# A change to a kernel

A Trainium2 kernel in raw Bass. Each change is traced through the code before it is run; then its result is given, and at the end why.

## The inputs

The reference program's inputs, by name, type and shape:

~~~text
L0_attn_x: float32 [8, 1024, 512]
L0_attn_norm_g: float32 [512]
L0_attn_norm_b: float32 [512]
L0_attn_Wq: float32 [512, 1024]
L0_attn_Wkv: float32 [512, 2048]
L0_attn_q_scale: float32 [64]
L0_attn_k_scale: float32 [64]
L0_attn_null_kv: float32 [16, 4, 64]
L0_attn_Wout: float32 [1024, 512]
L0_ffn_attn_mask: bool [2048, 2048]
L0_ffn_Wg: float32 [512, 16]
L0_ffn_Wq: float32 [16, 512, 64]
L0_ffn_bq: float32 [16, 64]
L0_ffn_Wkv: float32 [16, 512, 128]
L0_ffn_bkv: float32 [16, 128]
L0_ffn_Wo: float32 [16, 64, 512]
L0_ffn_bo: float32 [512]
L0_ffn_ln_g: float32 [512]
L0_ffn_ln_b: float32 [512]
~~~

## The kernel

This version passes the check below. Parts that the changes do not touch are left out, as marked.

~~~python
from contextlib import ExitStack
import numpy as np
import concourse.bass as bass
from concourse import mybir
F32 = mybir.dt.float32
F32R = mybir.dt.float32r
F16 = mybir.dt.float16
BF16 = mybir.dt.bfloat16
I32 = mybir.dt.int32
ALU = mybir.AluOpType
ACT = mybir.ActivationFunctionType
AXX = mybir.AxisListType.X
AXXY = mybir.AxisListType.XY
RMAX = bass.bass_isa.ReduceOp.max
P = 128
NB, N, DIM, H, DH = 8, 1024, 512, 16, 64
NT = N // P
KC = DIM // P
NP = H // 2
NU = NB * NP
NV20 = 20
SL = 48
BL = SL * NP
EPS = 1e-5
XS = 64.0
WS = 1024.0
QA = 1024.0
KA = 1024.0
CS = 1024.0
AS = 2048.0
WC = 388
VS = 16384.0
NEG = -1e30
LOW = -3e38
SLOPES = [2.0 ** (-0.5 * (i + 1)) for i in range(H)]
PIECES = [(qt, c) for qt in range(NT) for c in range(1 + qt // 4)]
STEPS = [(qc, [(kt, 0)]) if kt < 4 * qc + 2 else (qc, [(kt, 0), (kt + 1, 256)]) for qc in range(2) for kt in range(4 * qc + 3)]
NS = len(STEPS)
PL_POOL = (0, 4, 7)
W_PIECE = [45, 46, 48, 57, 64, 66, 70, 74, 77, 82, 84, 91]
W_MAX = [46, 49, 52, 57, 63, 64, 69, 74, 82, 82, 84, 91]
W_SCORE = [91, 94, 100, 105, 108, 114, 118, 122, 126, 132]
W_PLOW = [97, 100, 101, 108, 115, 116, 122, 128, 133, 135]
W_VALUE = [100, 105, 105, 115, 120, 127, 136, 136, 139, 140]
W_ON = [108, 144]
W_OTP = [112, 151]
W_OTS = [109, 150]
W_OTL = [111, 151]
W_OP = [117, 120, 139, 142, 153, 154, 163, 170]
W_ADD = [115, 121, 141, 146, 158, 158, 163, 177]
W_PROJ = [z for z in [-1, 7, 12, 23, 28, 32, 40, 43] for k in range(KC)]
W_KV = [2, 7, 13, 23, 29, 34, 41, 44]
W_VL = [3, 10, 15, 23, 27, 35, 42, 46]
W_STRIP = [29, 42]
W_SQ = [10, 27, 42, 48]
W_SS = [13, 23, 39, 49]
W_POW = [18, 30, 47, 53]
W_TP = [36, 45, 56, 69]
W_HI = [24, 35, 52, 58]
W_LO = [27, 39, 56, 65]
W_ROWS = [50, 94]
W_SHIFT = [69, 91]
W_CTP = [75, 99]
W_NX = [73, 95]
W_NL = [76, 102]
W_NTP = [87, 108]
W_NT = [87, 108]
W_XA = [-98, -94, -90, -86, -82, -78, -74, -70]
W_STAT = [-94, -90, -86, -82, -78, -74, -70, -66]
W_XB = [-60, -49, -37, -36, -23, -13, -11, 8]
W_XF = [-49, -47, -32, -28, -13, 1, 12, 21]
W_XH = [-44, -41, -28, -15, -12, 4, 14, 22]
W_XL = [-36, -36, -26, -8, -5, 9, 29, 34]
W_XTP = [-33, -30, -22, 4, 10, 20, 22, 41]
W_SMALL = [-63, -60, -58, -57, -53]
W_VSC = [-27]
W_BASE = [74, 85, 98, 103, 107, 125, 136, 152]
W_BN = [80, 85, 102, 113, 119, 132, 151, 167]
W_BM = [88, 93, 101, 114, 123, 140, 158, 177]
W_BA = [88, 97, 108, 122, 137, 145, 165, 184]
HOLD = [4.6, 5.2, 7.1, -60.5, 5.5]
LATE_ACT = [0, 1, 5, 6, 9, 10, 15, 16, 18, 24, 25, 27, 32, 33, 38, 39]
LATE_DVE = [1, 2, 6, 7, 10, 11, 16, 17, 19, 25, 26, 28, 33, 34, 39, 40]
SLOTS = range(-4, SL * NU + 200)
def due(slot, when, units=NU, period=SL):
    out = []
    for i, off in enumerate(when):
        if (slot - off) % period == 0 and 0 <= (slot - off) // period < units:
            out.append(((slot - off) // period, i))
    return sorted(out)
def due_base(slot, when, first):
    out = [(0, t) for t in range(NT) if SL + 6 * t + first == slot]
    return out + [(b, t) for b, t in due(slot, when, NB, BL) if b]
def width(m):
    qc, blocks = STEPS[m]
    kt, off = blocks[-1]
    return off + 512 - P * max(kt - 4 * qc, 0)
def due_ln(slot, when):
    return [(b, i) for b, i in due(slot, when, NB, BL) if b]
def due_op(slot, when):
    return [(u, t) for u, t in due(slot, when) if u % 2]
def ring_order():
    at, before = {}, {}
    last, read = [None] * 3, [-BL] * 3
    def take(slot, *who):
        i = read.index(min(read))
        at[who], before[who] = i, last[i]
        last[i], read[i] = who, slot
    for s in SLOTS:
        for u, i in due(s, W_PIECE):
            take(s + HOLD[0], "s", u, 2 * i)
            take(s + HOLD[1], "s", u, 2 * i + 1)
        for u, t in due_op(s, W_OP):
            take(s + HOLD[2], "op", u, t)
        for u, qc in due(s, W_NTP):
            take(s + HOLD[3], "nt", u, qc)
        for u, qc in due(s, W_OTP):
            take(s + HOLD[4], "otp", u, qc)
    return at, before
def fused_block(nc, x, norm_g, norm_b, Wq, Wkv, q_scale, k_scale, null_kv, Wout, ln_g, ln_b, out):
    with ExitStack() as ctx:
        def sb(name, shape, dt):
            return ctx.enter_context(nc.sbuf_tensor(name, shape, dt))
        def mk(name):
            return ctx.enter_context(nc.semaphore(name))
        PS = ctx.enter_context(nc.psum_tensor("PS", [P, 8, 512], F32))
        SB, AV, PJ = PS[:, 0:2, :], PS[:, 2:4, 0:264], PS[:, 4, 0:WC]
        WH = sb("WH", [P, KC, NP, WC], F16)
        WL = sb("WL", [P, KC, NP, WC], F16)
        WO = sb("WO", [P, 2, NP, DIM], F16)
        XT = sb("XT", [P, 8, N], F16)
        AR = sb("AR", [P, 12880], F32)
        KQ = AR[:, 0:4096].bitcast(F16).rearrange("p (s j n) -> p s j n", s=2, j=4)
        V = AR[:, 4096:6736].bitcast(F16).rearrange("p (t j c) -> p t j c", t=NV20, j=2)
        PR = AR[:, 6736:8784].rearrange("p (s h n) -> p s h n", s=2, h=2)
        PH = AR[:, 8784:10320].bitcast(F16).rearrange("p (s h n) -> p s h n", s=3, h=2)
        PL = AR[:, 10320:11856].bitcast(F16).rearrange("p (s h n) -> p s h n", s=3, h=2)
        CT = AR[:, 11856:12880].bitcast(F16).rearrange("p (s n) -> p s n", s=2)
        KH, QH, KL, QL = 0, 1, 2, 3
        ACC = sb("ACC", [P, NT, DIM], F32)
        OTF = sb("OT", [P, 2, N], F32)
        OTH = OTF[:, 0, :].bitcast(F16).rearrange("p (j n) -> p j n", j=2)
        OTL = OTF[:, 1, :].bitcast(F16).rearrange("p (j n) -> p j n", j=2)
        OTOK = sb("OTOK", [P, 4, P], F32)
        DS = sb("DS", [P, N], BF16)
        STF = sb("STR", [P, 2 * N], F32)
        ST = STF[:, :].bitcast(BF16).rearrange("p (s h n) -> p s h n", s=2, h=2)
        BQR = sb("BQR", [P, NP, 132], BF16)
        LG = sb("LG", [P, DIM], F32)
        LB = sb("LB", [P, DIM], F32)
        XW = sb("XW", [P, 2, DIM], F32)
        XB = sb("XB", [P, DIM], F32)
        XHL = sb("XHL", [P, 2, 8, P], F16)
        QKB = sb("QKB", [P, 3, 2, 264], F32)
        QKH = QKB[:, :, :, :].rearrange("p i t c -> p (i t c)").bitcast(F16).rearrange("p (i t c) -> p i t c", i=3, t=2)
        SQ2 = sb("SQ", [P, 2, 512], F32)
        SQ = SQ2[:, 0, :]
        CTK = sb("CTK", [P, 2, 4, P], F16)
        AL = sb("AL", [P, 8, P], F16)
        W2R = sb("W2R", [P, DH], F32)
        IDF = sb("IDF", [P, P], F32)
        IDH = sb("IDH", [P, P], F16)
        IDB = sb("IDB", [P, P], BF16)
        TRI = sb("TRI", [P, P], BF16)
        ONB = sb("ONB", [P, P], BF16)
        CB = sb("CB", [P, 4, H], F32)
        NBM = sb("NBM", [P, NT, H, 2], BF16)
        NB3 = sb("NB3", [P, 2, H, 2], F32)
        VNT = sb("VNT", [P, NP, 264], F16)
        PNX = sb("PNX", [P, 2, P], F16)
        PNT = sb("PNT", [P, 2, 2, P], F16)
        PN = sb("PN", [P, 4, 4], F32)
        NSC = sb("NSC", [P, 2, NT, 4], F32)
        MX = sb("MX", [P, 2, 4, 2, 4], F32)
        MM = sb("MM", [P, 8], F32)
        SS = sb("SS", [P, 2, 8], F32)
        RN = sb("RN", [P, 2, 8], F32)
        CL = sb("CL", [P, 2, NT, 4], F32)
        HALF = sb("HALF", [P, 8], F32)
        TWO = sb("TWO", [P, 8], F32)
        RL = sb("RL", [P, 2, 4], F32)
        BN = sb("BN", [P, 6], F32)
        MV = sb("MV", [P, 2, NT, 2], F32)
        RX = sb("RX", [P, 2, 5, NT], F32)
        VSC = sb("VSC", [P, 2, 2, NT], F32)
        BCB = OTF[:, 1, 0:512].rearrange("p (k c) -> p k c", k=KC)
        QS = OTF[:, 1, 512:640].rearrange("p (a c) -> p a c", a=2)
        ONE = OTF[0:8, 1, 640:768]
        GC = OTF[:, 1, 768:772]
        BC = OTF[:, 1, 772:776]
        AM = OTF[:, 1, 776:792]
        GS = OTF[:, 1, 792:796]
        DG = OTF[0:8, 1, 796:804]
        M8 = OTF[0:8, 1, 804:805]
        MSK = sb("MSK", [P, 16], F32)
        BQN = sb("BQN", [P, 2, NP, 4], F32)
        SLP = sb("SLP", [P, 1], F32)
        SLV = sb("SLV", [P, H], F32)
        SLG = sb("SLG", [P, H], F32)
        SC = sb("SC", [P, 16], F32)
        SIG, ISIG = SC[:, 2:3], SC[:, 3:4]
        ISQ, ISO = SC[:, 10:11], SC[:, 12:13]
# ... lines 203 to 209 left out
        WOS = AR[:, 6736:10832].rearrange("p (j n) -> p j n", j=8)
        WLF = WL[:, :, :, :].rearrange("p a b c -> p (a b c)").bitcast(F32)
        IOI = WLF[:, 5120:5184].bitcast(I32)
        IOF = WLF[:, 5184:5248]
        W2 = SQ[:, 400:464]
        WQT = WLF[:, 0:4096].rearrange("p (j n) -> p j n", j=NP)
        VST = STF[:, :].rearrange("p (j q c) -> p j q c", j=NP, c=64)
        HV = VST.rearrange("p j q c -> p q j c")
        VNF = VNT[:, :, :].rearrange("p j (q c) -> p j q c", c=66)
        NK = SQ[0:32, 0:128]
        NV = SQ[0:32, 128:192]
        NKT = SQ[:, 192:224].rearrange("p (j h n) -> p j h n", j=NP, h=2)
        RNK = SQ[0:32, 224:226]
        WNF = SQ[:, 256:384].rearrange("p (k j c) -> p k j c", k=KC, c=4)
        QM = SQ[:, 384:400].rearrange("p (a k) -> p a k", k=KC)
        BQA = OTOK[:, :, :]
        BQB = XB[:, :].rearrange("p (j c) -> p j c", c=128)
        DI = OTF[:, 0, :].bitcast(I32)
        ALF = OTF[:, 0, :]
        ALR = AL[:, :, :].rearrange("p j k -> p (j k)")
        def wq(j):
            if j < 2:
                return WQ0[:, :, 128 * j:128 * j + 128]
            if j < 6:
                return WQ1[:, :, 128 * j - 256:128 * j - 128]
            return WQ2[:, :, 128 * j - 768:128 * j - 640]
        LATE = [(z, j0, j1, off, k) for z, j0, j1, off in ((WK1, 2, 8, 0), (WV1, 2, 8, 260), (WQ1, 2, 6, 128), (WQ2, 6, 8, 128))
                for k in range(KC)]
        def late(i):
            z, j0, j1, off, k = LATE[i]
            scale = GS[:, k:k + 1] if off == 128 else AM[:, 1:2]
            src = z[:, k, :].rearrange("p (j c) -> p j c", c=128)
            return src, scale, WH[:, k, j0:j1, off:off + 128], WL[:, k, j0:j1, off:off + 128]
        BIAS = [(BQA[:, 0:2, :], BQR[:, 0:2, 0:128]), (BQN[:, 0, :, :], BQR[:, :, 128:132]),
# ... lines 244 to 247 left out
        s_pc, s_dc, s_sc, s_msk, s_bqp, s_slp, s_ala = (mk("s_" + z) for z in ("pc", "dc", "sc", "msk", "bqp", "slp", "ala"))
        s_id, s_io, s_sig, s_slv, s_ald = (mk("s_" + z) for z in ("id", "io", "sig", "slv", "ald"))
# ... lines 250 to 260 left out
        s_proj, s_kvev, s_vl, s_sq, s_ss, s_rn = (mk("s_" + z) for z in ("proj", "kvev", "vl", "sq", "ss", "rn"))
        s_nsc, s_t1, s_hi, s_lo = (mk("s_" + z) for z in ("nsc", "t1", "hi", "lo"))
        s_kq = [mk(f"s_kq{g}") for g in range(4)]
        s_str, s_s, s_mx, s_m, s_cz, s_c = (mk("s_" + z) for z in ("str", "s", "mx", "m", "cz", "c"))
        s_na, s_nx, s_nh, s_nl = (mk("s_" + z) for z in ("na", "nx", "nh", "nl"))
        s_ntp, s_nt, s_st, s_p, s_ph, s_pl, s_plp = (mk("s_" + z) for z in ("ntp", "nt", "st", "p", "ph", "pl", "plp"))
        s_av, s_o, s_rl, s_on = (mk("s_" + z) for z in ("av", "o", "rl", "on"))
        s_otp, s_ot, s_otl, s_op, s_add = (mk("s_" + z) for z in ("otp", "ot", "otl", "op", "add"))
        s_base, s_bn, s_wo, s_wop, s_vsc = (mk("s_" + z) for z in ("base", "bn", "wo", "wop", "vsc"))
        s_out = [mk(f"s_out{t}") for t in range(NT)]
        BANK, BEFORE = ring_order()
        def rb(*who):
            return PS[:, 5 + BANK[who], :]
        def bank_free(e, *who):
            if BEFORE[who] is None:
                return
            what, u, i = BEFORE[who]
            if what == "s":
                e.wait_ge(s_mx, 24 * u + i + 1)
            elif what == "op":
                e.wait_ge(s_add, NT * (u // 2) + i + 1)
            elif what == "nt":
                e.wait_ge(s_nt, 2 * (2 * u + i) + 2)
            else:
                e.wait_ge(s_otl, 2 * u + i + 1)
        class Once:
            def __init__(self, e):
                self.e = e
                self.met = {}
            def wait_ge(self, sem, value):
                if self.met.get(id(sem), 0) < value:
                    self.met[id(sem)] = value
                    self.e.wait_ge(sem, value)
        def chain(e, sem):
            n = [0]
            def step(ins):
                n[0] += 1
                ins.then_inc(sem, 1)
                e.wait_ge(sem, n[0])
            return step
        def pl_done(e, n):
            if n < 0:
                return
            u, m = divmod(n, NS)
            before = sum(z <= m for z in PL_POOL)
            if m in PL_POOL:
                e.wait_ge(s_plp, len(PL_POOL) * u + before)
            else:
                e.wait_ge(s_pl, (NS - len(PL_POOL)) * u + m + 1 - before)
        block = ctx.enter_context(nc.Block())
        @block.sync
        def _(e):
# ... lines 313 to 335 left out
            def turn_rows(b, t):
                w.wait_ge(s_xl, NT * b + t + 1)
                if b:
                    w.wait_ge(s_proj, (NP * b - 1) * NT + t + 1)
                e.dma_start_transpose(XT[:, :, P * t:P * t + P], XHL[:, t % 2, :, :].rearrange("p j c -> p (j c)")).then_inc(s_xt[t % 2], 16)
# ... lines 341 to 344 left out
            for s in SLOTS:
# ... lines 346 to 361 left out
                for u, qc in due(s, W_CTP):
                    w.wait_ge(s_c, 2 * u + qc + 1)
                    w.wait_ge(s_cz, 2 * (2 * u + qc) + 2)
                    if u > 1:
                        w.wait_ge(s_st, 2 * NS * (u - 1))
                    e.dma_start_transpose(CT[:, u % 2, 512 * qc:512 * qc + 512].rearrange("p (q n) -> p q n", q=4),
                                          CTK[:, qc, :, :].rearrange("p q r -> p (q r)")).then_inc(s_ct[qc], 16)
                for b, t in due_ln(s, W_XTP):
                    turn_rows(b, t)
                for u, g in due(s, W_TP):
                    i = 4 * u + g
                    if u > 1:
                        w.wait_ge(s_st, 2 * (NS * (u - 2) + (5, 7, 10, 10)[g]))
                    elif u:
                        w.wait_ge(s_spl, 24)
                    w.wait_ge(s_lo, i + 1)
                    for t in range(2):
                        c = 256 * g + P * t
# ... lines 380 to 388 left out
        def _(e):
# ... lines 390 to 401 left out
            def ln_hi(b, t):
                i = NT * b + t
                w.wait_ge(s_xf, i + 1)
                if i > 1:
                    w.wait_ge(s_xt[t % 2], 16 * (i // 2))
                e.activation(XHL[:, t % 2, 0:4, :], XW[:, t % 2, :].rearrange("p (k c) -> p k c", k=4), ACT.Copy).then_inc(s_xh, 1)
# ... lines 408 to 440 left out
            for s in SLOTS:
                for u, t in due(s, W_KV):
# ... lines 443 to 448 left out
                    if g > 2:
                        w.wait_ge(s_kq[(g - 3) % 4], 32 * ((g - 3) // 4 + 1))
                        w.wait_ge(s_nsc, g - 2)
                    e.activation(QKB[:, g % 3, t % 2, 0:260], PJ[:, 0:260], ACT.Copy).then_inc(s_kvev, 1)
                    if i >= NV20:
                        w.wait_ge(s_av, NS * ((i - NV20) // NT) + 4 + min((i - NV20) % NT, 6))
                    e.activation(V[:, i % NV20, :, 0:64], PJ[:, 260:388].rearrange("p (j c) -> p j c", j=2),
                                 ACT.Copy, scale=VSC[:, b % 2, 1, t:t + 1]).then_inc(s_kvev, 1)
                for u, g in due(s, W_HI):
                    i = 4 * u + g
                    w.wait_ge(s_t1, 2 * i + 2)
                    e.activation(QKH[:, i % 3, :, 0:256].rearrange("p t (j c) -> p t j c", c=64),
                                 SQ2[:, i % 2, :].rearrange("p (t j c) -> p t j c", t=2, c=64), ACT.Copy).then_inc(s_hi, 1)
                for u, qc in due(s, W_NT):
                    w.wait_ge(s_ntp, 2 * u + qc + 1)
                    if u:
                        w.wait_ge(s_o, 2 * (2 * (u - 1) + qc) + 2)
                    for h in range(2):
                        hs = slice(64 * h, 64 * h + 64)
                        e.activation(PNT[hs, qc, h, :], rb("nt", u, qc).bitcast(F16)[hs, 0:P], ACT.Copy).then_inc(s_nt, 1)
                for u, qc in due(s, W_OTS):
                    w.wait_ge(s_otp, 2 * u + qc + 1)
                    odd = u - 2 + (u + 1) % 2
                    if odd > 0:
                        w.wait_ge(s_op, NT * (odd // 2) + 4 * qc + 4)
                    e.activation(OTH[:, u % 2, 512 * qc:512 * qc + 512], rb("otp", u, qc)[:, :], ACT.Copy).then_inc(s_ot, 1)
                for u, m in due(s, W_SCORE):
                    n = NS * u + m
                    wide = width(m)
                    w.wait_ge(s_st, 2 * n + 2)
                    w.wait_ge(s_wo, 8)
                    pl_done(w, n - 2)
                    e.activation(PR[:, n % 2, :, 0:wide], SB[:, :, 0:wide], ACT.Exp, scale=SIG).then_inc(s_p, 1)
                    w.wait_ge(s_p, n + 1)
                    if n > 2:
                        w.wait_ge(s_av, n - 2)
                    e.activation(PH[:, n % 3, :, 0:wide], PR[:, n % 2, :, 0:wide], ACT.Copy).then_inc(s_ph, 1)
                for u, j in due(s, W_STRIP):
                    if u > 1:
# ... lines 488 to 491 left out
                    h = 2 * (u % NP) + j
                    e.activation(ST[:, u % 2, j, :], DS[:, :], ACT.Copy, scale=SLG[:, h:h + 1]).then_inc(s_str, 1)
                for u, qc in due(s, W_NX):
                    i = 2 * u + qc
# ... lines 496 to 530 left out
        def _(e):
# ... lines 532 to 538 left out
            e.tensor_copy(IOF[:, 0:40], IOI[:, 0:40]).then_inc(s_io, 1)
            pc(e.memset(STF[:, :], 0.0))
            e.memset(VNT[:, :, :], 0.0).then_inc(s_vz, 1)
            for I in (IDF, IDH):
                pc(e.memset(I[:, :], 0.0))
                ins = e.affine_select(out=I[:, :], in_=I[:, :], compare_op=ALU.not_equal, fill=1.0, base=0,
                                      pattern=[[-1, P]], channel_multiplier=1)
                if I is IDF:
                    pc(ins)
                else:
                    ins.then_inc(s_id, 1)
            pc(e.memset(HALF[:, :], -0.5))
            pc(e.memset(TWO[:, :], -2.0))
            pc(e.iota(DI, pattern=[[1, N]], base=-768, channel_multiplier=0))
# ... lines 553 to 575 left out
            def ln_small(b, part):
                R = RX[:, b % 2, :, :]
# ... lines 578 to 610 left out
            def ln_vsc(b):
                w.wait_ge(s_rx, 11 * (b + 1))
                if b > 1:
                    w.wait_ge(s_ss, 2 * 4 * NP * (b - 1))
                e.tensor_scalar(VSC[:, b % 2, 0, :], RX[:, b % 2, 3, :], SC[:, 11:12], None, ALU.mult).then_inc(s_vsc, 1)
                w.wait_ge(s_vsc, 4 * b + 1)
                e.tensor_tensor(VSC[:, b % 2, 1, :], VSC[:, b % 2, 0, :], TWO[:, :], ALU.pow).then_inc(s_vsc, 1)
                w.wait_ge(s_vsc, 4 * b + 2)
                e.tensor_scalar(CL[:, b % 2, :, 0:2], VSC[:, b % 2, 1, :].rearrange("p (t a) -> p t a", a=1).to_broadcast([P, NT, 2]),
                                1e-24 / (KA * KA), None, ALU.mult).then_inc(s_vsc, 1)
                w.wait_ge(s_vsc, 4 * b + 3)
                e.tensor_scalar(VSC[:, b % 2, 1, :], VSC[:, b % 2, 0, :], SC[:, 13:14], None, ALU.mult).then_inc(s_vsc, 1)
            def ln_lo(b, t):
                i = NT * b + t
                w.wait_ge(s_xh, i + 1)
                e.tensor_tensor(XHL[:, t % 2, 4:8, :], XW[:, t % 2, :].rearrange("p (k c) -> p k c", k=4), XHL[:, t % 2, 0:4, :],
                                ALU.subtract).then_inc(s_xl, 1)
# ... lines 628 to 639 left out
            DJ = WLF[:, 4096:5120].bitcast(I32)
            pc(e.iota(DJ, pattern=[[1, N]], base=-896, channel_multiplier=-1))
            pc(e.tensor_copy(DS[:, :], DJ))
            e.affine_select(out=DS[:, :], in_=DS[:, :], compare_op=ALU.is_ge, fill=-1e33, base=896,
                            pattern=[[-1, N]], channel_multiplier=1).then_inc(s_ds, 1)
            e.tensor_scalar(SLG[:, :], SLV[:, :], ISIG, None, ALU.mult).then_inc(s_ds, 1)
            for t in range(NT):
# ... lines 647 to 649 left out
            w.wait_ge(s_scd, 1)
            for i, (raw, row) in enumerate(BIAS):
                if i == 2:
                    ln_vsc(0)
                    pc(e.tensor_scalar(SC[:, 15:16], SC[:, 14:15], 1e-12 / KA, None, ALU.mult))
                    pc(e.tensor_tensor(SC[:, 15:16], SC[:, 15:16], SC[:, 15:16], ALU.mult))
                    for b in range(2):
                        pc(e.tensor_scalar(CL[:, b, :, 2:4], IDF[:, 0:16].rearrange("p (t c) -> p t c", c=2), 0.0, SC[:, 15:16],
                                           ALU.mult, ALU.add))
                bq(e.tensor_scalar(raw, raw, SC[:, 14:15], None, ALU.mult))
                bq(e.tensor_copy(row, raw))
                for r in (64, 96):
                    bq(e.tensor_tensor(raw[r:P], raw[r:P], row[r:P], ALU.subtract))
# ... lines 663 to 670 left out
            for s in SLOTS:
                for u, m in due(s, W_PLOW):
                    n = NS * u + m
                    wide = width(m)
                    if m in PL_POOL:
                        w.wait_ge(s_ph, n + 1)
                        if n > 2:
                            w.wait_ge(s_av, n - 2)
                        e.tensor_tensor(PL[:, n % 3, :, 0:wide], PR[:, n % 2, :, 0:wide], PH[:, n % 3, :, 0:wide],
                                        ALU.subtract).then_inc(s_plp, 1)
                for u, g in due(s, W_SQ):
                    i = 4 * u + g
                    w.wait_ge(s_kvev, 4 * i + 3)
                    if i > 1:
                        w.wait_ge(s_ss, 2 * i - 3)
                        w.wait_ge(s_hi, i - 1)
                        w.wait_ge(s_lo, i - 1)
                    T0 = QKB[:, i % 3, :, 0:256].rearrange("p t (j c) -> p t j c", c=64)
                    e.tensor_tensor(SQ2[:, i % 2, :].rearrange("p (t j c) -> p t j c", t=2, c=64), T0, T0, ALU.mult).then_inc(s_sq, 1)
                for u, g in due(s, W_POW):
                    i = 4 * u + g
                    w.wait_ge(s_ss, 2 * i + 2)
                    if i > 1:
                        w.wait_ge(s_t1, 2 * (i - 1))
# ... lines 695 to 716 left out
                for u, qc in due(s, W_ROWS):
                    i, p = 2 * u + qc, u % NP
                    rows = CTK[:, qc, :, :].rearrange("p q (h r) -> p q h r", h=2)
                    if u:
                        old = 4 * ((u - 1) % NP)
                        w.wait_ge(s_ct[qc], 16 * u)
                        w.wait_ge(s_na, i - 1)
                        e.memset(rows[:, :, :, old:old + 4], 0.0).then_inc(s_cz, 1)
                        w.wait_ge(s_cz, 2 * i + 1)
                    else:
                        e.memset(rows[:, :, :, 60:64], 0.0).then_inc(s_cz, 1)
                    e.memset(rows[:, :, :, 4 * p + 1:4 * p + 3], AS).then_inc(s_cz, 1)
                for u, qc in due(s, W_NL):
                    i = 2 * u + qc
                    to = PNX[:, qc, :].rearrange("p (h q r) -> p q h r", h=2, q=8)[:, 0:4, :, :]
                    of = PN[:, :, :].rearrange("p q (h n) -> p q h n", n=2)
                    w.wait_ge(s_nx, i + 1)
                    if u:
                        w.wait_ge(s_ntp, i - 1)
                    e.tensor_copy(to[:, :, :, 0:2], of).then_inc(s_nh, 1)
                    e.tensor_copy(to[:, :, :, 4:6], of).then_inc(s_nh, 1)
                    w.wait_ge(s_nh, 2 * i + 2)
                    e.tensor_tensor(to[:, :, :, 2:4], of, to[:, :, :, 0:2], ALU.subtract).then_inc(s_nl, 1)
                for b, t in due_ln(s, W_XL):
                    ln_lo(b, t)
# ... lines 742 to 750 left out
                for b, t in due_base(s, W_BA, 8):
                    i = NT * b + t
                    w.wait_ge(s_lgb, 32)
                    e.tensor_tensor(XB[:, :], XB[:, :], LB[:, :], ALU.add).then_inc(s_base, 1)
                    w.wait_ge(s_base, 3 * i + 2)
                    if b == 0:
# ... lines 757 to 768 left out
        def _(e):
# ... lines 770 to 807 left out
            def ln_xf(b, t):
                w.wait_ge(s_rx, 11 * (b + 1))
                if b:
                    w.wait_ge(s_x[t % 2], 16 * (NT * (b - 1) + 4 + t // 2 + 1))
                elif t > 1:
                    w.wait_ge(s_xl, t - 1)
                e.tensor_scalar(XW[:, t % 2, :], XW[:, t % 2, :] if b else ACC[:, t, :], MV[:, b % 2, t, 0:1], RX[:, b % 2, 2, t:t + 1],
                                ALU.subtract, ALU.mult).then_inc(s_xf, 1)
# ... lines 816 to 908 left out
            for s in SLOTS:
# ... lines 910 to 922 left out
                for u, t in due(s, W_VL):
                    b, i = u // NP, NT * u + t
                    w.wait_ge(s_kvev, 2 * i + 2)
                    w.wait_ge(s_vsc, 4 * (b + 1))
                    e.scalar_tensor_tensor(
                        out=V[:, i % NV20, :, 66:130], in0=PJ[:, 260:388].rearrange("p (j c) -> p j c", j=2),
                        scalar=VSC[:, b % 2, 1, t:t + 1], in1=V[:, i % NV20, :, 0:64], op0=ALU.mult,
                        op1=ALU.subtract).then_inc(s_vl, 1)
                for u, g in due(s, W_LO):
                    i = 4 * u + g
                    w.wait_ge(s_hi, i + 1)
                    e.tensor_tensor(QKH[:, i % 3, :, 256:512], SQ2[:, i % 2, :].rearrange("p (t c) -> p t c", t=2),
                                    QKH[:, i % 3, :, 0:256], ALU.subtract).then_inc(s_lo, 1)
                for u, qc in due(s, W_ON):
                    i = 2 * u + qc
                    w.wait_ge(s_o, 2 * i + 2)
                    w.wait_ge(s_on, i)
                    e.reciprocal(RL[:, :, :], AV.rearrange("p h (q c) -> p h q c", c=66)[:, :, :, 64]).then_inc(s_rl, 1)
                    w.wait_ge(s_rl, i + 1)
                    w.wait_ge(s_otp, i)
                    e.tensor_tensor(OTOK[:, :, :].rearrange("p q (h c) -> p h q c", h=2),
                                    AV.rearrange("p h (q c) -> p h q c", c=66)[:, :, :, 0:64],
                                    RL[:, :, :].rearrange("p h (q a) -> p h q a", a=1).to_broadcast([P, 2, 4, 64]),
                                    ALU.mult).then_inc(s_on, 1)
                for u, m in due(s, W_PLOW):
                    n = NS * u + m
                    wide = width(m)
                    if m not in PL_POOL:
                        w.wait_ge(s_ph, n + 1)
                        if n > 2:
                            w.wait_ge(s_av, n - 2)
                        e.tensor_tensor(PL[:, n % 3, :, 0:wide], PR[:, n % 2, :, 0:wide], PH[:, n % 3, :, 0:wide],
                                        ALU.subtract).then_inc(s_pl, 1)
                for u, qc in due(s, W_SHIFT):
                    i, p = 2 * u + qc, u % NP
# ... lines 958 to 960 left out
                    e.scalar_tensor_tensor(
                        out=MX[:, qc, :, :, 2:4], in0=nsc.rearrange("p q (h n) -> p q h n", n=2), scalar=8.0 * QA,
                        in1=NBM[:, 4 * qc:4 * qc + 4, 2 * p:2 * p + 2, :], op0=ALU.mult, op1=ALU.add).then_inc(s_m, 1)
                    w.wait_ge(s_nl, i)
                    e.scalar_tensor_tensor(
                        out=PN[:, :, :], in0=nsc, scalar=8.0 * QA,
                        in1=NB3[:, qc, 2 * p:2 * p + 2, :].rearrange("p (a h) n -> p a (h n)", a=1).to_broadcast([P, 4, 4]),
                        op0=ALU.mult, op1=ALU.add).then_inc(s_m, 1)
                    w.wait_ge(s_m, 3 * i + 2)
                    w.wait_ge(s_mx, 24 * u + (24 if qc else 8))
                    e.tensor_reduce(MM[:, :], MX[:, qc, :, :, :].rearrange("p q h c -> p (q h) c"), AXX, ALU.max).then_inc(s_m, 1)
                    w.wait_ge(s_m, 3 * i + 3)
                    w.wait_ge(s_cz, 2 * i + 2)
                    to = CTK[:, qc, :, 4 * p::64]
                    e.scalar_tensor_tensor(out=to, in0=MM[:, :].rearrange("p (q h) -> p q h", h=2), scalar=-1.0 / CS,
                                           in1=CB[:, :, 2 * p:2 * p + 2], op0=ALU.mult, op1=ALU.subtract).then_inc(s_c, 1)
                    w.wait_ge(s_c, i + 1)
                    e.scalar_tensor_tensor(
                        out=PN[:, :, :].rearrange("p q (h n) -> p (q h) n", n=2),
                        in0=to.rearrange("p q (h a) -> p (q h) a", a=1).to_broadcast([P, 8, 2]), scalar=CS,
                        in1=PN[:, :, :].rearrange("p q (h n) -> p (q h) n", n=2), op0=ALU.mult, op1=ALU.add).then_inc(s_na, 1)
                for u, qc in due(s, W_OTL):
                    w.wait_ge(s_ot, 2 * u + qc + 1)
                    cs = slice(512 * qc, 512 * qc + 512)
                    e.tensor_tensor(OTL[:, u % 2, cs], rb("otp", u, qc)[:, :], OTH[:, u % 2, cs], ALU.subtract).then_inc(s_otl, 1)
                for u, t in due_op(s, W_ADD):
                    b, i = u // NP, NT * (u // 2) + t
                    w.wait_ge(s_op, i + 1)
                    w.wait_ge(s_base, 3 * (NT * b + t) + 3)
                    if u % NP > 1:
                        w.wait_ge(s_add, i - NT + 1)
                    e.scalar_tensor_tensor(out=ACC[:, t, :], in0=rb("op", u, t)[:, :], scalar=ISO, in1=ACC[:, t, :],
                                           op0=ALU.mult, op1=ALU.add).then_inc(s_add, 1)
                for u, g in due(s, W_SS):
                    i = 4 * u + g
                    w.wait_ge(s_sq, i + 1)
                    if i > 1:
                        w.wait_ge(s_rn, i - 1)
                    e.tensor_reduce(SS[:, i % 2, :], SQ2[:, i % 2, :].rearrange("p (j c) -> p j c", c=64), AXX, ALU.add).then_inc(s_ss, 1)
                    w.wait_ge(s_ss, 2 * i + 1)
                    w.wait_ge(s_vsc, 4 * (u // NP + 1))
                    e.scalar_tensor_tensor(out=SS[:, i % 2, :], in0=SS[:, i % 2, :], scalar=1.0 / (KA * KA),
                                           in1=CL[:, u // NP % 2, 2 * g:2 * g + 2, :].rearrange("p t c -> p (t c)"),
                                           op0=ALU.mult, op1=ALU.max).then_inc(s_ss, 1)
                for b, t in due_ln(s, W_STAT):
                    ln_stats(b, t)
# ... lines 1007 to 1041 left out
        def _(e):
# ... lines 1043 to 1046 left out
            def null_columns(j):
                w.wait_ge(s_wqe, j + 1)
                for k in range(KC):
                    c = 32 * k + 4 * j
                    ins = e.matmul(PS[:, 2, c:c + 4], WQT[:, j, P * k:P * k + P], NKT[:, j, :, :].rearrange("p h n -> p (h n)"),
                                   start=True, stop=True)
                ins.then_inc(s_wn, 1)
            def bias(i):
                z = (WQ0, WQ1[:, :, 0:256], WQ1[:, :, 256:512], WQ2)[i]
                c = 256 * (i % 2)
                for k in range(KC):
                    ins = e.matmul(PS[:, 3 + i // 2, c:c + 256], BCB[:, k, :], z[:, k, :], start=k == 0, stop=k == KC - 1)
                if i % 2:
                    ins.then_inc(s_bq, 1)
# ... lines 1061 to 1091 left out
            def proj(u, j):
                b, p = divmod(u, NP)
                t, k = divmod(j, KC)
                i = NT * u + t
                xs = slice(P * t, P * t + P)
                if k == 0:
                    w.wait_ge(s_xt[t % 2], 16 * ((NT * b + t) // 2 + 1))
                    if u == 2:
                        w.wait_ge(s_spl, 28)
                        w.wait_ge(s_bqr, 4)
                    if i:
                        w.wait_ge(s_kvev, 2 * i)
                        w.wait_ge(s_vl, i)
                e.matmul(PJ, XT[:, k, xs], WH[:, k, p, :], start=k == 0, stop=False)
                if k == 0:
                    e.matmul(PJ[:, 128:260], ONB[:, :], BQR[:, p, :], start=False, stop=False, skip_group_check=True)
                e.matmul(PJ, XT[:, k, xs], WL[:, k, p, :], start=False, stop=False)
                ins = e.matmul(PJ, XT[:, 4 + k, xs], WH[:, k, p, :], start=False, stop=k == KC - 1)
                if k == KC - 1:
                    ins.then_inc(s_proj, 1)
            for s in SLOTS:
# ... lines 1113 to 1162 left out
                for u, m in due(s, W_VALUE):
                    qc, blocks = STEPS[m]
                    n = NS * u + m
                    w.wait_ge(s_ph, n + 1)
                    pl_done(w, n)
                    w.wait_ge(s_vl, NT * u + blocks[-1][0] + 1)
                    if blocks[0][0] == 0:
                        w.wait_ge(s_on, 2 * u + qc)
                    for kt, off in blocks:
                        rel = max(kt - 4 * qc, 0)
                        for h in range(2):
                            VV = V[:, (NT * u + kt) % NV20, h, :]
# ... lines 1175 to 1181 left out
                                               stop=False, skip_group_check=True)
                    ins.then_inc(s_av, 1)
                    if blocks[-1][0] == 4 * qc + 3:
                        w.wait_ge(s_nt, 2 * (2 * u + qc) + 2)
                        w.wait_ge(s_vn, 1)
                        for h in range(2):
                            e.matmul(AV[:, h, :], PNT[:, qc, h, :], VNT[:, u % NP, :], start=False, stop=True,
                                     skip_group_check=True).then_inc(s_o, 1)
                for u, t in due_op(s, W_OP):
                    p = u % NP
                    r = rb("op", u, t)
                    ts = slice(P * t, P * t + P)
                    bank_free(w, "op", u, t)
                    w.wait_ge(s_otl, 2 * u + t // 4 + 1)
                    w.wait_ge(s_wo, 8)
                    for j in range(2):
                        e.matmul(r[:, :], OTH[:, j, ts], WO[:, 0, p - 1 + j, :], start=j == 0, stop=False)
                        e.matmul(r[:, :], OTH[:, j, ts], WO[:, 1, p - 1 + j, :], start=False, stop=False)
                        ins = e.matmul(r[:, :], OTL[:, j, ts], WO[:, 0, p - 1 + j, :], start=False, stop=j == 1)
                    ins.then_inc(s_op, 1)
                for u, qc in due(s, W_NTP):
                    r = rb("nt", u, qc).bitcast(F16)
                    bank_free(w, "nt", u, qc)
                    w.wait_ge(s_nl, 2 * u + qc + 1)
                    e.transpose(r[:, 0:P], PNX[:, qc, :], IDH[:, :]).then_inc(s_ntp, 1)
                for u, qc in due(s, W_OTP):
                    r = rb("otp", u, qc)
                    bank_free(w, "otp", u, qc)
                    w.wait_ge(s_on, 2 * u + qc + 1)
                    for q in range(4):
                        ins = e.transpose(r[:, P * q:P * q + P], OTOK[:, q, :], IDF[:, :])
                    ins.then_inc(s_otp, 1)
                for u, j in due(s, W_PROJ):
                    proj(u, j)
_INS = ["L0_attn_x", "L0_attn_norm_g", "L0_attn_norm_b", "L0_attn_Wq", "L0_attn_Wkv", "L0_attn_q_scale",
        "L0_attn_k_scale", "L0_attn_null_kv", "L0_attn_Wout", "L0_ffn_ln_g", "L0_ffn_ln_b"]
def kernel(**inputs):
    import concourse.bacc as _bacc
    from concourse import mybir as _mybir
    from concourse.bass_utils import run_bass_kernel_spmd as _run
    nc = _bacc.Bacc("TRN2", target_bir_lowering=False, num_devices=1)
    arrays, args = {}, []
    for name in _INS:
        a = np.ascontiguousarray(inputs[name])
        arrays[f"in_{name}"] = a
        args.append(nc.dram_tensor(f"in_{name}", a.shape, _mybir.dt.from_np(a.dtype), kind="ExternalInput").ap())
    o = nc.dram_tensor("out_0", (NB, N, DIM), _mybir.dt.from_np(np.dtype("float32")), kind="ExternalOutput").ap()
# ... lines 1229 to 1232 left out
~~~

## The check

Each version is built for the chip and then run in the instruction-level simulator with its race detector on. The run must end, and the outputs must be finite and agree with the reference within bounds. A version can fail by a data race, a semaphore race, a deadlock, NaN or inf, wrong values, a read of memory that it has not written, or a refusal by the build. The simulator fills memory that was never written with NaN and refuses most reads of bytes that still belong to an earlier tile. The race detector takes semaphore waits and drains, with what follows from them, as order. Queue order serves between TensorE's matmuls and transposes, except in the row-tile case below; on another engine it does not order a compute instruction's write after an earlier compute instruction's read, whatever the distance. It also counts as data races, when nothing orders them, two engines on one PSUM bank and 32-partition quadrant, reads included; two matmuls from different row tiles of one tiling mode into one bank and quadrant; and two Pool instructions in which different Q7 cores both read or both write the same 16 partitions, the cores being counted from each operand's start partition. A wait on an engine's compute instruction covers its earlier compute instructions. Most reads of SBUF or PSUM bytes last written under another tensor's name are refused, padding included.

## Change 1, to the kernel above

~~~diff
--- before.py
+++ after.py
@@ -43,9 +43,9 @@
 W_PLOW = [97, 100, 101, 108, 115, 116, 122, 128, 133, 135]
 W_VALUE = [100, 105, 105, 115, 120, 127, 136, 136, 139, 140]
 W_ON = [108, 144]
-W_OTP = [112, 151]
 W_OTS = [109, 150]
 W_OTL = [111, 151]
+W_OTT = [112, 151]
 W_OP = [117, 120, 139, 142, 153, 154, 163, 170]
 W_ADD = [115, 121, 141, 146, 158, 158, 163, 177]
 W_PROJ = [z for z in [-1, 7, 12, 23, 28, 32, 40, 43] for k in range(KC)]
@@ -63,8 +63,7 @@
 W_CTP = [75, 99]
 W_NX = [73, 95]
 W_NL = [76, 102]
-W_NTP = [87, 108]
-W_NT = [87, 108]
+W_NTT = [80, 103]
 W_XA = [-98, -94, -90, -86, -82, -78, -74, -70]
 W_STAT = [-94, -90, -86, -82, -78, -74, -70, -66]
 W_XB = [-60, -49, -37, -36, -23, -13, -11, 8]
@@ -78,7 +77,7 @@
 W_BN = [80, 85, 102, 113, 119, 132, 151, 167]
 W_BM = [88, 93, 101, 114, 123, 140, 158, 177]
 W_BA = [88, 97, 108, 122, 137, 145, 165, 184]
-HOLD = [4.6, 5.2, 7.1, -60.5, 5.5]
+HOLD = [4.6, 5.2, 7.1]
 LATE_ACT = [0, 1, 5, 6, 9, 10, 15, 16, 18, 24, 25, 27, 32, 33, 38, 39]
 LATE_DVE = [1, 2, 6, 7, 10, 11, 16, 17, 19, 25, 26, 28, 33, 34, 39, 40]
 SLOTS = range(-4, SL * NU + 200)
@@ -112,10 +111,6 @@
             take(s + HOLD[1], "s", u, 2 * i + 1)
         for u, t in due_op(s, W_OP):
             take(s + HOLD[2], "op", u, t)
-        for u, qc in due(s, W_NTP):
-            take(s + HOLD[3], "nt", u, qc)
-        for u, qc in due(s, W_OTP):
-            take(s + HOLD[4], "otp", u, qc)
     return at, before
 def fused_block(nc, x, norm_g, norm_b, Wq, Wkv, q_scale, k_scale, null_kv, Wout, ln_g, ln_b, out):
     with ExitStack() as ctx:
@@ -139,9 +134,9 @@
         KH, QH, KL, QL = 0, 1, 2, 3
         ACC = sb("ACC", [P, NT, DIM], F32)
         OTF = sb("OT", [P, 2, N], F32)
-        OTH = OTF[:, 0, :].bitcast(F16).rearrange("p (j n) -> p j n", j=2)
-        OTL = OTF[:, 1, :].bitcast(F16).rearrange("p (j n) -> p j n", j=2)
+        OT = OTF[:, :, :].rearrange("p a n -> p (a n)").bitcast(F16).rearrange("p (u c j n) -> p u c j n", u=2, c=2, j=2)
         OTOK = sb("OTOK", [P, 4, P], F32)
+        OTK = sb("OTK", [P, 2, 4, P], F16)
         DS = sb("DS", [P, N], BF16)
         STF = sb("STR", [P, 2 * N], F32)
         ST = STF[:, :].bitcast(BF16).rearrange("p (s h n) -> p s h n", s=2, h=2)
@@ -159,7 +154,6 @@
         AL = sb("AL", [P, 8, P], F16)
         W2R = sb("W2R", [P, DH], F32)
         IDF = sb("IDF", [P, P], F32)
-        IDH = sb("IDH", [P, P], F16)
         IDB = sb("IDB", [P, P], BF16)
         TRI = sb("TRI", [P, P], BF16)
         ONB = sb("ONB", [P, P], BF16)
@@ -167,7 +161,7 @@
         NBM = sb("NBM", [P, NT, H, 2], BF16)
         NB3 = sb("NB3", [P, 2, H, 2], F32)
         VNT = sb("VNT", [P, NP, 264], F16)
-        PNX = sb("PNX", [P, 2, P], F16)
+        PNX = sb("PNX", [P, 2, 256], F16)
         PNT = sb("PNT", [P, 2, 2, P], F16)
         PN = sb("PN", [P, 4, 4], F32)
         NSC = sb("NSC", [P, 2, NT, 4], F32)
@@ -263,9 +257,11 @@
         s_kq = [mk(f"s_kq{g}") for g in range(4)]
         s_str, s_s, s_mx, s_m, s_cz, s_c = (mk("s_" + z) for z in ("str", "s", "mx", "m", "cz", "c"))
         s_na, s_nx, s_nh, s_nl = (mk("s_" + z) for z in ("na", "nx", "nh", "nl"))
-        s_ntp, s_nt, s_st, s_p, s_ph, s_pl, s_plp = (mk("s_" + z) for z in ("ntp", "nt", "st", "p", "ph", "pl", "plp"))
+        s_st, s_p, s_ph, s_pl, s_plp = (mk("s_" + z) for z in ("st", "p", "ph", "pl", "plp"))
+        s_nt = [mk("s_nt0"), mk("s_nt1")]
         s_av, s_o, s_rl, s_on = (mk("s_" + z) for z in ("av", "o", "rl", "on"))
-        s_otp, s_ot, s_otl, s_op, s_add = (mk("s_" + z) for z in ("otp", "ot", "otl", "op", "add"))
+        s_oth, s_otl, s_op, s_add = (mk("s_" + z) for z in ("oth", "otl", "op", "add"))
+        s_ot = [mk("s_ot0"), mk("s_ot1")]
         s_base, s_bn, s_wo, s_wop, s_vsc = (mk("s_" + z) for z in ("base", "bn", "wo", "wop", "vsc"))
         s_out = [mk(f"s_out{t}") for t in range(NT)]
         BANK, BEFORE = ring_order()
@@ -277,12 +273,8 @@
             what, u, i = BEFORE[who]
             if what == "s":
                 e.wait_ge(s_mx, 24 * u + i + 1)
-            elif what == "op":
+            else:
                 e.wait_ge(s_add, NT * (u // 2) + i + 1)
-            elif what == "nt":
-                e.wait_ge(s_nt, 2 * (2 * u + i) + 2)
-            else:
-                e.wait_ge(s_otl, 2 * u + i + 1)
         class Once:
             def __init__(self, e):
                 self.e = e
@@ -366,6 +358,19 @@
                         w.wait_ge(s_st, 2 * NS * (u - 1))
                     e.dma_start_transpose(CT[:, u % 2, 512 * qc:512 * qc + 512].rearrange("p (q n) -> p q n", q=4),
                                           CTK[:, qc, :, :].rearrange("p q r -> p (q r)")).then_inc(s_ct[qc], 16)
+                for u, qc in due(s, W_NTT):
+                    w.wait_ge(s_nl, 2 * u + qc + 1)
+                    if u:
+                        w.wait_ge(s_o, 2 * (2 * (u - 1) + qc) + 2)
+                    e.dma_start_transpose(PNT[:, qc, :, :], PNX[:, qc, 0:256]).then_inc(s_nt[qc], 16)
+                for u, qc in due(s, W_OTT):
+                    w.wait_ge(s_otl, 2 * u + qc + 1)
+                    w.wait_ge(s_oth, 2 * u + qc + 1)
+                    odd = u - 2 + (u + 1) % 2
+                    if odd > 0:
+                        w.wait_ge(s_op, NT * (odd // 2) + 4 * qc + 4)
+                    e.dma_start_transpose(OT[:, u % 2, qc, :, :].rearrange("p j (q n) -> p (j q) n", n=P),
+                                          OTK[:, :, :, :].rearrange("p j q n -> p (j q n)")).then_inc(s_ot[qc], 16)
                 for b, t in due_ln(s, W_XTP):
                     turn_rows(b, t)
                 for u, g in due(s, W_TP):
@@ -459,19 +464,21 @@
                     w.wait_ge(s_t1, 2 * i + 2)
                     e.activation(QKH[:, i % 3, :, 0:256].rearrange("p t (j c) -> p t j c", c=64),
                                  SQ2[:, i % 2, :].rearrange("p (t j c) -> p t j c", t=2, c=64), ACT.Copy).then_inc(s_hi, 1)
-                for u, qc in due(s, W_NT):
-                    w.wait_ge(s_ntp, 2 * u + qc + 1)
-                    if u:
-                        w.wait_ge(s_o, 2 * (2 * (u - 1) + qc) + 2)
-                    for h in range(2):
-                        hs = slice(64 * h, 64 * h + 64)
-                        e.activation(PNT[hs, qc, h, :], rb("nt", u, qc).bitcast(F16)[hs, 0:P], ACT.Copy).then_inc(s_nt, 1)
+                for u, g in due(s, W_SQ):
+                    i = 4 * u + g
+                    w.wait_ge(s_kvev, 4 * i + 3)
+                    if i > 1:
+                        w.wait_ge(s_ss, 2 * i - 3)
+                        w.wait_ge(s_hi, i - 1)
+                        w.wait_ge(s_lo, i - 1)
+                    e.activation(SQ2[:, i % 2, :].rearrange("p (t c) -> p t c", t=2), QKB[:, i % 3, :, 0:256], ACT.Square).then_inc(s_sq, 1)
                 for u, qc in due(s, W_OTS):
-                    w.wait_ge(s_otp, 2 * u + qc + 1)
-                    odd = u - 2 + (u + 1) % 2
-                    if odd > 0:
-                        w.wait_ge(s_op, NT * (odd // 2) + 4 * qc + 4)
-                    e.activation(OTH[:, u % 2, 512 * qc:512 * qc + 512], rb("otp", u, qc)[:, :], ACT.Copy).then_inc(s_ot, 1)
+                    i = 2 * u + qc
+                    w.wait_ge(s_on, i + 1)
+                    if i:
+                        old = i - 1
+                        w.wait_ge(s_ot[old % 2], 16 * (old // 2 + 1))
+                    e.activation(OTK[:, 0, :, :], OTOK[:, :, :], ACT.Copy).then_inc(s_oth, 1)
                 for u, m in due(s, W_SCORE):
                     n = NS * u + m
                     wide = width(m)
@@ -539,14 +546,9 @@
             e.tensor_copy(IOF[:, 0:40], IOI[:, 0:40]).then_inc(s_io, 1)
             pc(e.memset(STF[:, :], 0.0))
             e.memset(VNT[:, :, :], 0.0).then_inc(s_vz, 1)
-            for I in (IDF, IDH):
-                pc(e.memset(I[:, :], 0.0))
-                ins = e.affine_select(out=I[:, :], in_=I[:, :], compare_op=ALU.not_equal, fill=1.0, base=0,
-                                      pattern=[[-1, P]], channel_multiplier=1)
-                if I is IDF:
-                    pc(ins)
-                else:
-                    ins.then_inc(s_id, 1)
+            pc(e.memset(IDF[:, :], 0.0))
+            e.affine_select(out=IDF[:, :], in_=IDF[:, :], compare_op=ALU.not_equal, fill=1.0, base=0,
+                            pattern=[[-1, P]], channel_multiplier=1).then_inc(s_id, 1)
             pc(e.memset(HALF[:, :], -0.5))
             pc(e.memset(TWO[:, :], -2.0))
             pc(e.iota(DI, pattern=[[1, N]], base=-768, channel_multiplier=0))
@@ -678,15 +680,9 @@
                             w.wait_ge(s_av, n - 2)
                         e.tensor_tensor(PL[:, n % 3, :, 0:wide], PR[:, n % 2, :, 0:wide], PH[:, n % 3, :, 0:wide],
                                         ALU.subtract).then_inc(s_plp, 1)
-                for u, g in due(s, W_SQ):
-                    i = 4 * u + g
-                    w.wait_ge(s_kvev, 4 * i + 3)
-                    if i > 1:
-                        w.wait_ge(s_ss, 2 * i - 3)
-                        w.wait_ge(s_hi, i - 1)
-                        w.wait_ge(s_lo, i - 1)
-                    T0 = QKB[:, i % 3, :, 0:256].rearrange("p t (j c) -> p t j c", c=64)
-                    e.tensor_tensor(SQ2[:, i % 2, :].rearrange("p (t j c) -> p t j c", t=2, c=64), T0, T0, ALU.mult).then_inc(s_sq, 1)
+                for u, qc in due(s, W_OTL):
+                    w.wait_ge(s_oth, 2 * u + qc + 1)
+                    e.tensor_tensor(OTK[:, 1, :, :], OTOK[:, :, :], OTK[:, 0, :, :], ALU.subtract).then_inc(s_otl, 1)
                 for u, g in due(s, W_POW):
                     i = 4 * u + g
                     w.wait_ge(s_ss, 2 * i + 2)
@@ -728,11 +724,11 @@
                     e.memset(rows[:, :, :, 4 * p + 1:4 * p + 3], AS).then_inc(s_cz, 1)
                 for u, qc in due(s, W_NL):
                     i = 2 * u + qc
-                    to = PNX[:, qc, :].rearrange("p (h q r) -> p q h r", h=2, q=8)[:, 0:4, :, :]
+                    to = PNX[:, qc, :].rearrange("p (a q r) -> p q a r", a=4, r=8)[:, 0:4, 0::3, :]
                     of = PN[:, :, :].rearrange("p q (h n) -> p q h n", n=2)
                     w.wait_ge(s_nx, i + 1)
                     if u:
-                        w.wait_ge(s_ntp, i - 1)
+                        w.wait_ge(s_nt[qc], 16 * u)
                     e.tensor_copy(to[:, :, :, 0:2], of).then_inc(s_nh, 1)
                     e.tensor_copy(to[:, :, :, 4:6], of).then_inc(s_nh, 1)
                     w.wait_ge(s_nh, 2 * i + 2)
@@ -939,7 +935,8 @@
                     w.wait_ge(s_on, i)
                     e.reciprocal(RL[:, :, :], AV.rearrange("p h (q c) -> p h q c", c=66)[:, :, :, 64]).then_inc(s_rl, 1)
                     w.wait_ge(s_rl, i + 1)
-                    w.wait_ge(s_otp, i)
+                    w.wait_ge(s_oth, i)
+                    w.wait_ge(s_otl, i)
                     e.tensor_tensor(OTOK[:, :, :].rearrange("p q (h c) -> p h q c", h=2),
                                     AV.rearrange("p h (q c) -> p h q c", c=66)[:, :, :, 0:64],
                                     RL[:, :, :].rearrange("p h (q a) -> p h q a", a=1).to_broadcast([P, 2, 4, 64]),
@@ -979,10 +976,6 @@
                         out=PN[:, :, :].rearrange("p q (h n) -> p (q h) n", n=2),
                         in0=to.rearrange("p q (h a) -> p (q h) a", a=1).to_broadcast([P, 8, 2]), scalar=CS,
                         in1=PN[:, :, :].rearrange("p q (h n) -> p (q h) n", n=2), op0=ALU.mult, op1=ALU.add).then_inc(s_na, 1)
-                for u, qc in due(s, W_OTL):
-                    w.wait_ge(s_ot, 2 * u + qc + 1)
-                    cs = slice(512 * qc, 512 * qc + 512)
-                    e.tensor_tensor(OTL[:, u % 2, cs], rb("otp", u, qc)[:, :], OTH[:, u % 2, cs], ALU.subtract).then_inc(s_otl, 1)
                 for u, t in due_op(s, W_ADD):
                     b, i = u // NP, NT * (u // 2) + t
                     w.wait_ge(s_op, i + 1)
@@ -1182,7 +1175,7 @@
                                                stop=False, skip_group_check=True)
                     ins.then_inc(s_av, 1)
                     if blocks[-1][0] == 4 * qc + 3:
-                        w.wait_ge(s_nt, 2 * (2 * u + qc) + 2)
+                        w.wait_ge(s_nt[qc], 16 * (u + 1))
                         w.wait_ge(s_vn, 1)
                         for h in range(2):
                             e.matmul(AV[:, h, :], PNT[:, qc, h, :], VNT[:, u % NP, :], start=False, stop=True,
@@ -1190,27 +1183,15 @@
                 for u, t in due_op(s, W_OP):
                     p = u % NP
                     r = rb("op", u, t)
-                    ts = slice(P * t, P * t + P)
+                    ts = slice(P * (t % 4), P * (t % 4) + P)
                     bank_free(w, "op", u, t)
-                    w.wait_ge(s_otl, 2 * u + t // 4 + 1)
+                    w.wait_ge(s_ot[t // 4], 16 * (u + 1))
                     w.wait_ge(s_wo, 8)
                     for j in range(2):
-                        e.matmul(r[:, :], OTH[:, j, ts], WO[:, 0, p - 1 + j, :], start=j == 0, stop=False)
-                        e.matmul(r[:, :], OTH[:, j, ts], WO[:, 1, p - 1 + j, :], start=False, stop=False)
-                        ins = e.matmul(r[:, :], OTL[:, j, ts], WO[:, 0, p - 1 + j, :], start=False, stop=j == 1)
+                        e.matmul(r[:, :], OT[:, j, t // 4, 0, ts], WO[:, 0, p - 1 + j, :], start=j == 0, stop=False)
+                        e.matmul(r[:, :], OT[:, j, t // 4, 0, ts], WO[:, 1, p - 1 + j, :], start=False, stop=False)
+                        ins = e.matmul(r[:, :], OT[:, j, t // 4, 1, ts], WO[:, 0, p - 1 + j, :], start=False, stop=j == 1)
                     ins.then_inc(s_op, 1)
-                for u, qc in due(s, W_NTP):
-                    r = rb("nt", u, qc).bitcast(F16)
-                    bank_free(w, "nt", u, qc)
-                    w.wait_ge(s_nl, 2 * u + qc + 1)
-                    e.transpose(r[:, 0:P], PNX[:, qc, :], IDH[:, :]).then_inc(s_ntp, 1)
-                for u, qc in due(s, W_OTP):
-                    r = rb("otp", u, qc)
-                    bank_free(w, "otp", u, qc)
-                    w.wait_ge(s_on, 2 * u + qc + 1)
-                    for q in range(4):
-                        ins = e.transpose(r[:, P * q:P * q + P], OTOK[:, q, :], IDF[:, :])
-                    ins.then_inc(s_otp, 1)
                 for u, j in due(s, W_PROJ):
                     proj(u, j)
 _INS = ["L0_attn_x", "L0_attn_norm_g", "L0_attn_norm_b", "L0_attn_Wq", "L0_attn_Wkv", "L0_attn_q_scale",
@@ -1219,7 +1200,7 @@
     import concourse.bacc as _bacc
     from concourse import mybir as _mybir
     from concourse.bass_utils import run_bass_kernel_spmd as _run
-    nc = _bacc.Bacc("TRN2", target_bir_lowering=False, num_devices=1)
+    nc = _bacc.Bacc("TRN2", target_bir_lowering=False, num_devices=1, dynamic_dma_scratch_size=4096)
     arrays, args = {}, []
     for name in _INS:
         a = np.ascontiguousarray(inputs[name])
~~~

### Trace

1. The diff, hunk by hunk.
- `W_OTP`, `W_NTP`, `W_NT` go; `W_OTT = [112, 151]` and `W_NTT = [80, 103]` come. `HOLD` and `ring_order` lose "nt" and "otp", so the three ring PSUM banks (5 to 7) serve only "s" and "op".
- `OTH`/`OTL` become `OT` over the same `OTF`; `OTK` (F16) is new; `IDH` goes; `PNX` grows to 256 columns.
- Semaphores: `s_nt` and `s_ot` become pairs, `s_oth` is new, `s_ntp` and `s_otp` go. `bank_free` loses two arms.
- Sync queue: two new transpose DMAs, PNX to PNT and OTK to OT.
- ACT: the PNT copies go, `W_SQ` arrives as Square, and `W_OTS` writes `OTK[:, 0]`.
- Pool: `IDH` setup and `W_SQ` go, `W_OTL` arrives, and `W_NL` has a new view and wait.
- DVE: `W_OTL` goes; `W_ON` waits on `s_oth` and `s_otl`.
- PE: the two transposes go; value and output projections wait on the DMA semaphores.
- The build gets `dynamic_dma_scratch_size=4096`.

2. Space, in bytes per partition. WH, WL 49664; WO, XT 32768; AR 51520; ACC 16384; OT 8192; OTOK, OTK, DS 6144; STR 8192; BQR 2112; LG, LB 4096; XW 4096; XB 2048; XHL 4096; QKB 6336; SQ 4096; CTK, AL 4096; W2R, IDF, IDB, TRI, ONB 1536; CB, NBM, NB3 1024; VNT 4224; PNX, PNT 2048; small tensors about 2200. The sum is about 214,870. The Trainium skill gives 224 KiB active less 16 KiB of descriptor scratch, about 208 KiB. The old total was 2304 less, about 212,570, and fitted. With 4 KiB of scratch the limit becomes about 220 KiB, so the new total fits. Whether Pool issues DMAs that need the larger ring lies in left-out lines.

3. Null transpose, indices. `"p (a q r) -> p q a r", a=4, r=8` gives q=8 and column 64a+8q+r; `0::3` picks a=0 and a=3. Columns 0..31 and 192..223 are written. The transpose sends column 128j+c to partition c of `PNT[:, qc, j, :]`: a=0 lands on partitions 0..31 of j=0, a=3 on partitions 64..95 of j=1. The old ACT copies put head h on partitions 64h.. of `PNT[.., h, :]`, so the layouts agree. Are columns 64..191 and r=6,7 written? The old ACT copies read all 128 columns that the transpose had moved, while only r 0..5 of q 0..3 were written, so an initialisation existed in left-out lines; its extent over 256 columns is not shown.

4. Null transpose, order. For u=0, qc=0 the queue waits `s_nl >= 1`, Pool's last write into that half. At u=5, qc=1 it waits `s_nl >= 12` and `s_o >= 2*(2*4+1)+2 = 20`, both matmuls that read the previous `PNT[:, 1]`. Pool rewrites PNX after `s_nt[qc] >= 16*u`, the full count of transpose u-1. PE waits `16*(u+1)`. Could two DMAs share one semaphore in flight? DMA u waits on `s_o` of u-1, whose matmuls waited for `s_nt[qc]` at 16u, so no. The last, u=63, needs 1024 on each semaphore. Closed.

5. Output transpose, indices. `OT` has 4096 F16 values, so n=512. `OT[:, u%2, qc]` viewed as `(j q) n` is [128, 8, 128], from 1024 columns of OTK: block 4j+q receives features by tokens. PE reads `OT[:, j, t//4, 0 or 1, ts]` with ts inside 512. Index j is u%2, and p-1+j gives the even and then the odd pair. Hi and lo match.

6. Output transpose, order. For i=0: ON, then ACT after `s_on >= 1`, then Pool after `s_oth >= 1`, then the DMA after both. For i=1, ACT rewrites `OTK[:, 0]` only after `s_ot[0] >= 16`; that DMA waited `s_otl >= 1`, so Pool's read is covered too. Pool's write of `OTK[:, 1]` follows `s_oth >= 2`, hence the same DMA. ON for i waits `s_oth >= i` and `s_otl >= i`, the two readers of OTOK. The chain also leaves only one transpose in flight on `s_ot`. Slot reuse at u=2: odd=1, wait `s_op >= 4*qc+4`, the projections of u=1 that read that half; at u=3 odd is again 1, which frees slot 1. OP for u=63 waits 1024. Closed.

7. Does the DMA overwrite setup data in `OTF`? u=0 now covers `OTF[:, 0, :]` (ALF, DI) and u=1 `OTF[:, 1, :]` (BCB, QS and others). The first write follows Pool, ACT, DVE and PE work inside the main loop, so their setup reads are covered; the tensor's name is the same.

8. Square on ACT. i=0: `s_kvev >= 3` means t=0 and t=1 are in QKB; KV t=1 sits at offset 7, SQ at 10. ACT waits for its own increments, which also covers its earlier setup reads of `SQ`. At i=6 it waits `s_ss >= 9`, `s_hi >= 5`, `s_lo >= 5`, so i=4 is done with `SQ2[:, 0]`. Pool lost its `s_kvev` wait: does its later read of QKB still have order? POW waits `s_ss >= 2*i+2`, DVE waited `s_sq`, and ACT waited for QKB. That carries it. Pool's setup reads of `SQ` before slot 10 sit partly in left-out lines. The Trainium skill lists Square among ACT functions.

9. IDF on Pool: the affine_select now only raises `s_id`. The next `pc(e.memset(HALF...))` waits on a later Pool instruction and covers it, so the Pool read of `IDF[:, 0:16]` is ordered. `s_pc` is lower by two; `chain` counts for itself, and any absolute wait on it elsewhere is left out.

10. Deadlock. NTT 80/103 follows NL 76/102, and the old `s_o` comes at 105-48=57 and 140-48=92. OTT 112/151 follows OTS 109/150 and OTL 111/151; its `s_op` need at u=2 is slots 190 and 218 against 208 and 247. OP 117 and 153 follow. SS for g=1 at 23 blocks DVE until ACT's SQ at 27; HI at 24 needs only the first SS at 13, and LO for i-2 is at 17. SCORE m=7 at relative slot 26 needs PLOW m=5 at 20 and value m=4 at 24. No loop back to DVE shows.

11. Ring without the two users, odd unit: pieces 3a, 3b and OP4 fill the banks at 57; OP5 at 58 takes 3a's bank (MAX at 57); 4a takes 3b; 4b takes OP4's bank (ADD at 62), while MAX at 63 waits on it. 5a takes OP5's, also 62; OP6 at 67 takes 4b. Even unit: ADD0 at 67 waits for OP0 at 69, whose prior piece is released by 64. Nothing closes on itself.

12. Weighing. No fault follows from the printed lines. The riskiest access is the single `OTK` rewritten while its transpose may run; `w.wait_ge(s_ot[old % 2], 16 * (old // 2 + 1))` closes it. The residue is unseen: PNX initialisation, absolute `s_pc` waits, the smaller scratch. The forecast is a pass.

Verdict before the run: it passes the check (chance of passing: 77 in 100).

### Result

The version failed with a data race.

~~~text
RaceCondition: Single-core race (core 0)
READ(CL) without proper synchronization with prior op WRITE(CL) which is Pool instruction #107, but this READ is only synchronized with Pool instructions through #104.
Prior Instruction I-12109 :  PL TensorScalarPtr wait:S[s_pc]>=42 out=[dt.float32@CL_set+2:[[64, 128], [4, 8], [1, 2]]] in=[dt.float32@IDF_set:[[128, 128], [1, 16]], 0, dt.float32@SC_set+15:[[16, 128], [1, 1]]] op0=AluOpType.mult reverse0=False op1=AluOpType.add reverse1=False apply_transpose=False is_tensor_scalar_addr=False is_scalar_tensor_tensor=False is_tensor_tensor_scan=False negate_second_output=False  update:S[s_pc]++1
Current Instruction I-17515 : DVE TensorScalarPtr wait:S[s_ss]>=1 out=[dt.float32@SS_set:[[16, 128], [1, 8]]] in=[dt.float32@SS_set:[[16, 128], [1, 8]], 0.00000095367431640625, dt.float32@CL_set:[[64, 128], [1, 8]]] op0=AluOpType.mult reverse0=False op1=AluOpType.max reverse1=False apply_transpose=False is_tensor_scalar_addr=False is_scalar_tensor_tensor=True is_tensor_tensor_scan=False negate_second_output=False  update:S[s_ss]++1
~~~

## Trying a fix

DVE's second `SS` instruction for i=0 reads `CL[:, 0, 0:2, :]`; Pool #107 wrote columns 2:4 of each group. The read waits for `s_ss` and `s_vsc >= 4`. `ln_vsc(0)` ends with the fourth `s_vsc` increment, Pool #104. The two `SC[:, 15:16]` instructions are #105 and #106, then #107 and #108 fill `CL` for b=0 and b=1. Before the change, `s_sq` came from Pool after all of these, so the wait on it covered them; Square on ACT removes that edge. A repair must order the constant write for b=0, #107, before this DVE read. Moving `ln_vsc(0)` behind both constant writes lets the existing `s_vsc` wait cover them, without an absolute `s_pc` count. It writes only `CL` columns 0:2. `SC[:, 14:15]` is already read at i=0 of the same loop.

~~~diff
--- before.py
+++ after.py
@@ -653,5 +653,4 @@
             for i, (raw, row) in enumerate(BIAS):
                 if i == 2:
-                    ln_vsc(0)
                     pc(e.tensor_scalar(SC[:, 15:16], SC[:, 14:15], 1e-12 / KA, None, ALU.mult))
                     pc(e.tensor_tensor(SC[:, 15:16], SC[:, 15:16], SC[:, 15:16], ALU.mult))
@@ -659,4 +658,5 @@
                         pc(e.tensor_scalar(CL[:, b, :, 2:4], IDF[:, 0:16].rearrange("p (t c) -> p t c", c=2), 0.0, SC[:, 15:16],
                                            ALU.mult, ALU.add))
+                    ln_vsc(0)
                 bq(e.tensor_scalar(raw, raw, SC[:, 14:15], None, ALU.mult))
                 bq(e.tensor_copy(row, raw))
~~~

The fourth `s_vsc` increment now comes from a Pool instruction behind both `CL` fills, so `s_vsc >= 4` covers them. No count, tensor or semaphore is added, and the four moved instructions need nothing that `ln_vsc(0)` supplies. Later DVE reads follow Pool's loop work through `s_hi`. The remaining risk is another hidden edge that `s_sq` carried, or the unseen extent of the `PNX` initialisation. A pass is likelier. Chance of passing: 77 in 100.

The patched version passed the check.

The run confirms that the `CL` race is gone and that no further fault shows in the simulator; the patched version was not run on a chip. The patch cures the fault with a real order. The first `s_vsc` increments now come four Pool instructions later, so what waits for them now waits for those four as well. These are the four that the try calls moved; the diff itself moves `ln_vsc(0)` behind them. A DVE wait for `s_pc` at 44 before the `CL` read would also do. The try's sentence that later DVE reads follow Pool's loop work through `s_hi` is not true of every read: `SS` for i=1 stands at slot 23, before the first `W_LO` wait on `s_hi` at slot 27, and the later `s_hi` chain rests on left-out lines that raise `s_t1`. The patch does not need that chain. DVE's wait for `s_vsc >= 4` at i=0 covers both constant fills, for b=0 and b=1, and so covers every later DVE read of those columns.

## Why change 1 failed

The check's own rule decides the case: a wait on an engine's compute instruction covers that engine's earlier compute instructions, and none of its later ones. The protection before the change was incidental, since `w.wait_ge(s_sq, i + 1)` was there for `SQ2`. The Trainium skill's overview page says that engines synchronise only through semaphores, so a chip lacks this order too and could read stale `CL`; whether timing would hide it was not run.

The trace in hindsight. Step 8 went wrong. It followed the moved square for its data and asked only about the square's own buffers: of `QKB`, "does its later read of QKB still have order?", and of setup reads of `SQ`. It did not ask what else DVE had learnt about Pool from `s_sq`. The unstated assumption was that moving an increment to another engine matters only for the buffers that the moved instruction touches.

Step 9 came close: it named the Pool read of `IDF[:, 0:16]`, made by the very instruction that writes `CL[:, b, :, 2:4]`, but checked only its input.

The printed waits of `W_SS` leave the read open at i=0. The `s_rn` wait is skipped, `s_ss` is DVE's own and `s_sq` is now ACT's, which leaves `s_vsc`. The message shows that no left-out wait closes the gap.

Step 12's "No fault follows from the printed lines" is therefore false.

To carry over. When an instruction moves to another engine and takes its semaphore along, list every instruction that waits on that semaphore and check which earlier reads and writes of the old engine, in the setup or in the loop, that wait was covering for it and for what follows it. Operands unrelated to the moved instruction are included. Each such order that is still needed must come from another wait, or from a drain with what follows from it.
